# Tail block of the GNN layer (last 392 output nodes): new host column order, two half-width final loads, and a per-half scale, flip and finish chain

A Trainium2 kernel in raw Bass, reviewed for correctness before it was run.

## The reference

~~~python
import numpy as np
import jax
import jax.numpy as jnp
def _softmax(x, axis=-1):
    return jax.nn.softmax(x, axis=axis)
def _gelu(x):
    return jax.nn.gelu(x, approximate=True)
def _silu(x):
    return jax.nn.silu(x)
def _sigmoid(x):
    return jax.nn.sigmoid(x)
def _layernorm(x, axis=-1, eps=1e-05):
    m = jnp.mean(x, axis=axis, keepdims=True)
    v = jnp.var(x, axis=axis, keepdims=True)
    return (x - m) / jnp.sqrt(v + eps)
def _scatter_add(tgt, idx, src, axis=0):
    return tgt.at[idx].add(src)
def _segment_sum(src, seg, n):
    return jax.ops.segment_sum(src, seg, n)
kernel_name = 'mk_adj_preln_d1_adj_r2_53883b'
def setup_inputs(seed: int=0):
    np.random.seed(seed)
    _w = jnp.asarray
    def _rec_inputs():
        import jax
        import jax.numpy as jnp
        _gk = jax.random.key(seed)
        x = 8.953e-05 + 1 * jax.random.normal(jax.random.fold_in(_gk, 1), (5000, 64), jnp.float32)
        _w = (1.0 + jnp.arange(5000, dtype=jnp.float32)) ** (-0.5)
        _w = _w / _w.mean()
        _pij = jnp.clip(0.0032 * _w[:, None] * _w[None, :], 0.0, 1.0)
        _a = jax.random.uniform(jax.random.fold_in(_gk, 2), (5000, 5000)) < _pij
        _a = jnp.logical_or(_a, jnp.eye(5000, dtype=bool))
        _af = _a.astype(jnp.float32)
        _af = _af * jax.random.uniform(jax.random.fold_in(_gk, 3), (5000, 5000), jnp.float32, 0.05, 1)
        adj = _af
        return (x, adj)
    x, adj = _rec_inputs()
    def _L0_gnn_setup():
        import jax, jax.numpy as jnp
        import numpy as np
        N = 5000
        F = 64
        H = 64
        EPS = 1e-07
        key = jax.random.key(seed)
        k1, k2, k3, k4, k5 = jax.random.split(key, 5)
        x = jax.random.normal(k1, (N, F), dtype=jnp.float32)
        adj_matrix = jax.random.uniform(k2, (N, N), dtype=jnp.float32)
        num_neighbors = jax.random.uniform(k3, (N,), dtype=jnp.float32)
        fc_w = jax.random.normal(k4, (H, 2 * F), dtype=jnp.float32) / np.sqrt(2 * F)
        fc_b = jax.random.normal(k5, (H,), dtype=jnp.float32) * 0.01
        return {'x': x, 'adj_matrix': adj_matrix, 'num_neighbors': num_neighbors, 'fc_w': fc_w, 'fc_b': fc_b}
    _L0_gnn_all = _L0_gnn_setup()
    _L0_gnn_in = {k: v for k, v in _L0_gnn_all.items() if k in ('num_neighbors', 'fc_w', 'fc_b')}
    del _L0_gnn_all
    return {'x': x, 'adj': adj, 'L0_gnn_num_neighbors': _L0_gnn_in['num_neighbors'], 'L0_gnn_fc_w': _L0_gnn_in['fc_w'], 'L0_gnn_fc_b': _L0_gnn_in['fc_b']}
def reference(x, adj, L0_gnn_num_neighbors, L0_gnn_fc_w, L0_gnn_fc_b):
    import jax
    import jax.numpy as jnp
    def _L0_gnn_ref(x, adj_matrix, num_neighbors, fc_w, fc_b):
        import jax, jax.numpy as jnp
        import numpy as np
        N = 5000
        F = 64
        H = 64
        EPS = 1e-07
        neighbors = adj_matrix @ x
        neighbors = neighbors / (num_neighbors[:, None] + EPS)
        self_and_neighbor = jnp.concatenate([x, neighbors], axis=-1)
        out = self_and_neighbor @ fc_w.T + fc_b
        return jax.nn.relu(out)
    h = jnp.maximum(_layernorm(x, axis=-1), 0.0)
    x = x + _L0_gnn_ref(h, adj, L0_gnn_num_neighbors, L0_gnn_fc_w, L0_gnn_fc_b)
    return x
_drawn_inputs = setup_inputs
def setup_inputs(seed=0):
    import zlib
    import numpy as np
    out = dict(_drawn_inputs(seed))
    spreads = {}
    factors = {}
    for name, (base, spread) in spreads.items():
        noise = np.random.default_rng([zlib.crc32(name.encode()), seed]).standard_normal(out[name].shape)
        drawn = base * np.exp(spread * noise) if base else spread * noise
        out[name] = jnp.asarray(drawn.astype(out[name].dtype))
    for name, factor in factors.items():
        out[name] = (out[name] * factor).astype(out[name].dtype)
    return out
~~~

## The kernel before

This version passed the check below.

~~~python
from contextlib import ExitStack
import numpy as np
import concourse.bass as bass
from concourse import mybir
ALU = mybir.AluOpType
ACT = mybir.ActivationFunctionType
F32 = mybir.dt.float32
AX_X = mybir.AxisListType.X
LANES = 128
BLOCK = 512
RUN = BLOCK // LANES
HALF = 64
RAW = 32768
LANDINGS = 24
REM_STEP = 4
REM_GAP = 8
LN_EPS = 1e-5
DIV_EPS = 1e-7
P = 512
GROUPS = [(0, 5, 0), (5, 4, 3), (9, 1, 5)]
ALIGN = 1
BANK_BLOCKS = (0, 2, 4, 5, 7, 9)
STEPS = [(4, 4, 4, 4, 4, 4, 4, 4, 4, 4), (4, 4, 4, 4, 4, 4, 4, 2, 2, 1), (4, 4, 4, 4, 4, 4, 4, 2, 2, 1)]
RING = [(12, 0), (16, 4), (82, 62)]
def gnn_layer(nc, x, adj_groups, num_neighbors, fc_t, fc_b, out):
    N, F = x.shape
    assert F == HALF
    CH = N // LANES
    REM = N - CH * LANES
    TILES = CH + 1
    FULL = CH // RUN
    TAIL_RUN = CH - FULL * RUN
    TAIL0 = FULL * BLOCK
    REM0 = CH * LANES
    ROWS = FULL * RUN
    SIDE = (N - TAIL0) // 2
    LAST_LANES = SIDE // 2
    PAD0 = LAST_LANES // 32 * 32
    assert 0 < REM <= 32 and TAIL_RUN == RUN - 1 and TILES % (2 * RUN) == 0 and FULL % 2 and 4 * LAST_LANES == N - TAIL0
    G = len(GROUPS)
    BT = 2 * RUN
    SETS = TILES // BT
    PAIRS = FULL // 2
    LAST = PAIRS + 1
    ALONE = [n - m for m, n in zip(BANK_BLOCKS, BANK_BLOCKS[1:])].index(1)
    WIDTH = [v.shape[1] for v in adj_groups]
    WIDEST = max(WIDTH) // BLOCK
    def banks(g):
        return range(GROUPS[g][2], GROUPS[g + 1][2] if g + 1 < G else LAST + 1)
    def sides(g, b):
        w = SIDE if b == LAST else BLOCK // 2 if b == ALONE else BLOCK
        c = (BANK_BLOCKS[b] - GROUPS[g][0]) * BLOCK
        return [(0, c, w), (1, c + w, w)]
    LOADS = []
    for g in range(G):
        for m in range(FULL + 1):
            n = RUN if m < FULL else TAIL_RUN
            LOADS += [(g, m, i, min(n, i + STEPS[g][m])) for i in range(0, n, STEPS[g][m])]
    FIRST_LOAD = [[ld[0] for ld in LOADS].index(g) for g in range(G)]
    def place(n):
        g, m, i0, _ = LOADS[n]
        return (RING[g][1] + m * RUN + i0) % RING[g][0] * WIDTH[g]
    def place_end(n):
        return place(n) + (LOADS[n][3] - LOADS[n][2]) * WIDTH[LOADS[n][0]]
    def loads_before(n):
        over = [k + 1 for k in range(n) if place(k) < place_end(n) and place(n) < place_end(k)]
        return max(over + [n - LANDINGS + 1, 0])
    assert max(place_end(n) for n in range(len(LOADS))) <= RAW
    TURN_AFTER = {(0, 3): 1, (0, 7): 2, (0, 13): 3, (0, 21): 4}
    WEIGH_AFTER = {(0, 5): 1, (0, 11): 2, (0, 19): 3, (0, 27): 4}
    SPREAD_AFTER = (0, 38)
    REM_AFTER = {(0, 33): 0, (1, 15): 1, (1, 23): 2}
    FLIP_AFTER = {(1, 7): 0, (1, 9): 1, (1, 11): 2, (2, 9): 3, (2, 13): 4}
    PRELOAD_AFTER = (1, 19)
    LN_OPS = 8
    REM_LOADS = [sum(1 + (w % (2 * BLOCK) > 0) for w in WIDTH[:g + 1]) for g in range(G - 1)]
    with ExitStack() as ctx:
        def sb(name, shape, dt=F32):
            return ctx.enter_context(nc.sbuf_tensor(name, shape, dt))
        def sem(name):
            return ctx.enter_context(nc.semaphore(name))
        raw = sb("raw", [LANES, RAW])
        adj_rem = sb("adj_rem", [LANES, WIDEST, BLOCK + REM_GAP])
        x_sb = sb("x_sb", [LANES, TILES, F])
        out_sb = sb("out_sb", [LANES, TILES, F])
        g_sb = sb("g_sb", [LANES, TILES, F])
        cen = sb("cen", [LANES, BT * F])
        h_pairs = [sb(f"h_pairs{i}", [LANES, BT * F]) for i in range(2)]
        adj_rem_last = h_pairs[1]
        ht = [sb(f"ht{i}", [LANES, BLOCK]) for i in range(2)]
        ht_rows = sb("ht_rows", [LANES, 2 * SIDE])
        ht_rem = sb("ht_rem", [LANES, LANES])
        rnn_bc = sb("rnn_bc", [LANES, SETS, BLOCK])
        sums = [sb(f"sums{i}", [LANES, BLOCK]) for i in range(2)]
        nn = sb("nn", [LANES, TILES])
        rnn = sb("rnn", [LANES, TILES])
        rnn_diag = [sb(f"rnn_diag{i}", [LANES, 2, BLOCK]) for i in range(2)]
        own_half = sb("own_half", [LANES, LANES])
        w_both = sb("w_both", [2 * F, 2, 2 * F])
        bias_row = sb("bias_row", [LANES, F])
        ones = sb("ones", [LANES, LANES])
        bias = sb("bias", [LANES, F])
        ident = sb("ident", [LANES, LANES])
        ident_twice = sb("ident_twice", [LANES, F])
        mean = sb("mean", [LANES, BT])
        var = sb("var", [LANES, BT])
        std = sb("std", [LANES, BT])
        rstd = sb("rstd", [LANES, BT])
        warm = sb("warm", [LANES, 1])
        acc = [ctx.enter_context(nc.psum_tensor(f"acc{b}", [LANES, BLOCK], F32)) for b in range(LAST)]
        turned = ctx.enter_context(nc.psum_tensor("turned", [LANES, BLOCK], F32))
        y = [ctx.enter_context(nc.psum_tensor(f"y{s}", [LANES, BLOCK], F32)) for s in range(2)]
        acc.append(turned)
        x_cleared = sem("x_cleared")
        x_loaded = [sem("x_loaded_main"), sem("x_loaded_last")]
        nn_cleared = sem("nn_cleared")
        nn_loaded = sem("nn_loaded")
        weights_cleared = sem("weights_cleared")
        weights_loaded = sem("weights_loaded")
        bias_cleared = sem("bias_cleared")
        bias_loaded = sem("bias_loaded")
        bias_spread = sem("bias_spread")
        bias_copied = sem("bias_copied")
        landed = [sem(f"landed{k}") for k in range(LANDINGS)]
        rem_loaded = sem("rem_loaded")
        rem_last_loaded = sem("rem_last_loaded")
        ln_dve = sem("ln_dve")
        ln_act = sem("ln_act")
        ident_cleared = sem("ident_cleared")
        ident_ready = sem("ident_ready")
        warm_ready = sem("warm_ready")
        rem_cleared = sem("rem_cleared")
        rnn_chain = sem("rnn_chain")
        diag_ready = sem("diag_ready")
        ones_ready = sem("ones_ready")
        halves_ready = sem("halves_ready")
        turned_done = sem("turned_done")
        turned_copied = sem("turned_copied")
        weighed = sem("weighed")
        g_copied = sem("g_copied")
        self_copied = sem("self_copied")
        spread_done = sem("spread_done")
        spread_copied = sem("spread_copied")
        load_used = sem("load_used")
        rem_used = sem("rem_used")
        scaled = sem("scaled")
        flipped = sem("flipped")
        summed = sem("summed")
        out_ready = sem("out_ready")
        stored = sem("stored")
        last_stored = sem("last_stored")
        def flat(v):
            return v.rearrange("p t f -> p (t f)")
        def blocks(v, m0, m1):
            return v[:, 0:ROWS, :].rearrange("p (i m) f -> p i (m f)", m=FULL)[:, :, m0 * F:m1 * F]
        def tail(v):
            return v[0:LAST_LANES, ROWS:TILES, :].rearrange("p (s i) f -> p s (i f)", s=2)
        def tail_nodes(v):
            return v[TAIL0:N, :].rearrange("(s p i) f -> p s (i f)", s=2, i=2)
        def tail_half(v, i):
            return v[0:LAST_LANES, ROWS:TILES, :].rearrange("p (s i) f -> p i s f", s=2)[:, i, :, :]
        def split(v):
            return v.rearrange("p (i k) -> p i k", i=RUN)
        def tile_major(v, r=RUN):
            return v.rearrange("k (p i) -> k i p", i=r)
        def halves(v):
            return v.rearrange("p (s c) -> p s c", s=2)
        def weighed_tiles(i):
            return y[i // 2][:, i % 2 * 4 * F:(i % 2 + 1) * 4 * F]
        def weighed_parts(k, part):
            return y[k][:].rearrange("p (i s q f) -> p i s q f", i=2, s=2, q=2)[:, :, :, part, :]
        def bcast(v):
            return v.unsqueeze(2).to_broadcast([LANES, v.shape[1], F])
        def loaded(n):
            return landed[n % LANDINGS], 16 * (n // LANDINGS) + 16
        block = ctx.enter_context(nc.Block())
        @block.sync
        def _(sp):
            def load(n):
                g, m, i0, i1 = LOADS[n]
                w = WIDTH[g]
                if loads_before(n):
                    sp.wait_ge(load_used, loads_before(n))
                r = RUN if m < FULL else TAIL_RUN
                rows = adj_groups[g][m * BLOCK:m * BLOCK + r * LANES, 0:w].rearrange("(p i) c -> p (i c)", i=r)
                sp.dma_start(raw[:, place(n):place_end(n)], rows[:, i0 * w:i1 * w]).then_inc(loaded(n)[0], 16)
            def load_x(k):
                r = slice(ROWS // 2 * k, ROWS // 2 * (k + 1))
                sp.dma_start(x_sb[:, r, :], x[0:TAIL0, :].rearrange("(p r) f -> p r f", r=ROWS)[:, r, :]
                             ).then_inc(x_loaded[0], 16)
            load_x(0)
            load_x(1)
            sp.dma_start(tail(x_sb)[0:PAD0], tail_nodes(x)[0:PAD0]).then_inc(x_loaded[1], 16)
            sp.wait_ge(weights_cleared, 1)
            for s in range(2):
                k = slice(s * F, (s + 1) * F)
                sp.dma_start(w_both[k, s, :].rearrange("r (k c) -> r k c", k=2), fc_t.rearrange("(k r) c -> r k c", k=2)
                             ).then_inc(weights_loaded, 16)
            for n in range(len(LOADS)):
                load(n)
            sp.wait_ge(out_ready, LAST)
            sp.dma_start(out[0:TAIL0, :].rearrange("(p r) f -> p (r f)", r=ROWS), flat(out_sb[:, 0:ROWS, :])
                         ).then_inc(stored, 16)
            sp.wait_ge(stored, 16)
        @block.gpsimd
        def _(pool):
            nc.gpsimd.memset(ident[:], 0.0).then_inc(ident_cleared, 1)
            pool.wait_ge(ident_cleared, 1)
            nc.gpsimd.affine_select(out=ident[:], in_=ident[:], compare_op=ALU.not_equal, fill=1.0, base=0,
                                    pattern=[[-1, LANES]], channel_multiplier=1).then_inc(ident_ready, 1)
            nc.gpsimd.memset(bias_row[:], 0.0).then_inc(bias_cleared, 1)
            nc.gpsimd.memset(ones[:], 1.0).then_inc(bias_cleared, 1)
            nc.gpsimd.memset(adj_rem[:], 0.0).then_inc(rem_cleared, 1)
            nc.gpsimd.memset(ht_rem[:], 0.0).then_inc(rem_cleared, 1)
            nc.gpsimd.memset(own_half[:], 0.0).then_inc(ones_ready, 1)
            pool.wait_ge(ones_ready, 1)
            for s in range(2):
                k = slice(s * HALF, (s + 1) * HALF)
                nc.gpsimd.memset(own_half[k, k], 1.0).then_inc(ones_ready, 1)
            pool.wait_ge(ones_ready, 3)
            pool.wait_ge(turned_done, SETS - 1)
            nc.gpsimd.memset(adj_rem_last[:], 0.0).then_inc(rem_cleared, 1)
        @block.scalar
        def _(act):
            def load_rem(g):
                w = WIDTH[g]
                if g:
                    act.wait_ge(rem_used, 1)
                else:
                    act.wait_ge(rem_cleared, 2)
                rows = adj_groups[g][REM0:N, 0:w]
                lanes = slice(0, REM * REM_STEP, REM_STEP)
                k = w // (2 * BLOCK) * 2
                act.dma_start(adj_rem[lanes, 0:k, 0:BLOCK],
                              rows[:, 0:k * BLOCK].rearrange("r (k c) -> r k c", k=k)).then_inc(rem_loaded, 16)
                if w > k * BLOCK:
                    act.dma_start(halves(adj_rem[lanes, k, :])[:, :, 0:BLOCK // 2],
                                  rows[:, k * BLOCK:w].rearrange("r (s c) -> r s c", s=2)).then_inc(rem_loaded, 16)
                if g == 1:
                    act.wait_ge(rem_cleared, 3)
                    act.dma_start(halves(adj_rem_last[lanes, :])[:, :, 0:SIDE],
                                  adj_groups[G - 1][REM0:N, :].rearrange("r (s c) -> r s c", s=2)).then_inc(rem_last_loaded, 16)
            def load_few():
                act.wait_ge(bias_cleared, 1)
                act.dma_start(bias_row[0:1, :], fc_b.rearrange("(a f) -> a f", a=1)).then_inc(bias_loaded, 16)
                act.wait_ge(x_cleared, 1)
                act.dma_start(tail(x_sb)[PAD0:LAST_LANES], tail_nodes(x)[PAD0:LAST_LANES]).then_inc(x_loaded[1], 16)
            def load_counts():
                act.wait_ge(nn_cleared, 1)
                act.dma_start(nn[:, 0:ROWS], num_neighbors[0:TAIL0].rearrange("(p r) -> p r", r=ROWS)
                              ).then_inc(nn_loaded, 16)
                act.dma_start(nn[0:LAST_LANES, ROWS:TILES].rearrange("p (s i) -> p s i", s=2),
                              num_neighbors[TAIL0:N].rearrange("(s p i) -> p s i", s=2, i=2)).then_inc(nn_loaded, 16)
            def ln_square(b):
                act.wait_ge(ln_dve, LN_OPS * b + 3)
                nc.scalar.activation(sums[0][:], cen[:], ACT.Square).then_inc(ln_act, 1)
            def ln_std(b):
                act.wait_ge(ln_dve, LN_OPS * b + 5)
                nc.scalar.activation(std[:], var[:], ACT.Sqrt).then_inc(ln_act, 1)
            def copy_turned(b):
                act.wait_ge(turned_done, b + 1)
                if b >= 2:
                    act.wait_ge(weighed, b - 1)
                if b == SETS - 1:
                    for s in range(2):
                        k = turned[HALF:LANES, :].rearrange("k (s i p) -> k s p i", s=2, i=2)[:, s, 0:LAST_LANES, :]
                        nc.scalar.activation(ht_rows[HALF:LANES, s * SIDE:(s + 1) * SIDE].rearrange("k (p i) -> k p i", i=2),
                                             k, ACT.Copy)
                    nc.scalar.activation(
                        ht_rem[HALF:LANES, 0:REM * REM_STEP].rearrange("k (p i z) -> k p i z", i=2, z=REM_STEP)[:, :, :, 0],
                        k[:, LAST_LANES - REM // 2:LAST_LANES, :], ACT.Copy)
                nc.scalar.activation(ht[b % 2][:], turned[:], ACT.Copy).then_inc(turned_copied, 1)
            def copy_g(b):
                act.wait_ge(weighed, b + 1)
                to = g_sb[:, BT * b:BT * (b + 1), :].rearrange("p (s i) f -> p i s f", s=2)
                for k in range(2):
                    nc.scalar.activation(to[:, 2 * k:2 * k + 2, :, :], weighed_parts(k, 1), ACT.Copy).then_inc(g_copied, 1)
            def copy_spread(b):
                act.wait_ge(spread_done, b + 1)
                w = BLOCK if b != ALONE else BLOCK // 2 + SIDE
                nc.scalar.activation(rnn_bc[:, b, 0:w], y[b % 2][:, 0:w], ACT.Copy).then_inc(spread_copied, 1)
            act.wait_ge(warm_ready, 1)
            nc.scalar.activation(std[:, 0:1], warm[:], ACT.Sqrt)
            load_few()
            for b in range(SETS):
                ln_square(b)
                ln_std(b)
                if b == 0:
                    copy_turned(0)
                else:
                    copy_g(b - 1)
                    copy_turned(b)
                if b == 1:
                    load_counts()
                    load_rem(0)
            copy_g(SETS - 1)
            for b in range(SETS):
                copy_spread(b)
            load_rem(1)
            act.wait_ge(out_ready, LAST + 1)
            act.dma_start(tail_nodes(out), tail(out_sb)).then_inc(last_stored, 16)
            act.wait_ge(last_stored, 16)
        @block.vector
        def _(dve):
            nc.vector.memset(warm[:], 1.0).then_inc(warm_ready, 1)
            nc.vector.memset(x_sb[PAD0:LANES, ROWS:TILES, :], 0.0).then_inc(x_cleared, 1)
            nc.vector.memset(w_both[:], 0.0).then_inc(weights_cleared, 1)
            nc.vector.memset(nn[:], 1.0).then_inc(nn_cleared, 1)
            def parts(b):
                if b < PAIRS:
                    rows = x_sb[:, 0:ROWS, :].rearrange("p (i m) f -> p i m f", m=FULL)[:, :, 2 * b:2 * b + 2, :]
                    return [(rows, lambda v: v.rearrange("p (i s) -> p i s", s=2),
                             lambda v: v.rearrange("p (i s f) -> p i s f", s=2, f=F))]
                both = [x_sb[:, FULL - 1:ROWS:FULL, :], x_sb[:, ROWS:TILES, :]]
                return [(both[s], lambda v, s=s: v.rearrange("p (i s) -> p s i", s=2)[:, s, :],
                         lambda v, s=s: v.rearrange("p (i s f) -> p s i f", s=2, f=F)[:, s, :, :]) for s in range(2)]
            def normalize(b):
                base = LN_OPS * b
                dve.wait_ge(x_loaded[0], 32)
                if b == SETS - 1:
                    dve.wait_ge(x_loaded[1], 32)
                for rows, narrow, wide in parts(b):
                    last = nc.vector.tensor_reduce(narrow(mean[:]), rows, AX_X, ALU.add)
                last.then_inc(ln_dve, 1)
                dve.wait_ge(ln_dve, base + 1)
                nc.vector.tensor_scalar(mean[:], mean[:], 1.0 / F, None, ALU.mult).then_inc(ln_dve, 1)
                dve.wait_ge(ln_dve, base + 2)
                for rows, narrow, wide in parts(b):
                    m = narrow(mean[:])
                    last = nc.vector.tensor_tensor(wide(cen[:]), rows, m.unsqueeze(len(m.shape)).to_broadcast(list(rows.shape)),
                                                   ALU.subtract)
                last.then_inc(ln_dve, 1)
                dve.wait_ge(ln_act, 2 * b + 1)
                nc.vector.tensor_reduce(var[:], sums[0][:].rearrange("p (t f) -> p t f", f=F), AX_X, ALU.add
                                        ).then_inc(ln_dve, 1)
                dve.wait_ge(ln_dve, base + 4)
                nc.vector.tensor_scalar(var[:], var[:], 1.0 / F, LN_EPS, ALU.mult, ALU.add).then_inc(ln_dve, 1)
                dve.wait_ge(ln_act, 2 * b + 2)
                nc.vector.reciprocal(rstd[:], std[:]).then_inc(ln_dve, 1)
                dve.wait_ge(ln_dve, base + 6)
                c = cen[:].rearrange("p (t f) -> p t f", f=F)
                nc.vector.tensor_tensor(c, c, bcast(rstd[:]), ALU.mult).then_inc(ln_dve, 1)
                dve.wait_ge(ln_dve, base + 7)
                if b >= 2:
                    dve.wait_ge(turned_done, b - 1)
                nc.vector.tensor_scalar(h_pairs[b % 2][:], cen[:], 0.0, None, ALU.max).then_inc(ln_dve, 1)
            def add_bias(b):
                if b == 0:
                    dve.wait_ge(bias_spread, 1)
                    nc.vector.tensor_copy(bias[:], acc[SETS - 1][:, 0:F]).then_inc(bias_copied, 1)
                    dve.wait_ge(bias_copied, 1)
                for k in range(2):
                    dve.wait_ge(g_copied, 2 * b + k + 1)
                    for s in range(2):
                        m = 2 * b + s
                        to = blocks(out_sb, m, m + 1) if m < FULL else out_sb[:, ROWS:TILES, :]
                        last = nc.vector.tensor_tensor(to[:, 2 * k:2 * k + 2, :], weighed_parts(k, 0)[:, :, s, :],
                                                       bias[:].unsqueeze(1).to_broadcast([LANES, 2, F]), ALU.add)
                    last.then_inc(self_copied, 1)
            def invert_neighbors():
                dve.wait_ge(nn_loaded, 32)
                nc.vector.tensor_scalar(nn[:], nn[:], DIV_EPS, None, ALU.add).then_inc(rnn_chain, 1)
                dve.wait_ge(rnn_chain, 1)
                nc.vector.reciprocal(rnn[:], nn[:]).then_inc(rnn_chain, 1)
            def expand(b):
                dve.wait_ge(rnn_chain, 2)
                if b >= 2:
                    dve.wait_ge(spread_done, b - 1)
                m = BANK_BLOCKS[b]
                to = rnn_diag[b % 2]
                if b != ALONE:
                    shape = [LANES, RUN, LANES]
                    for s in range(2):
                        last = nc.vector.tensor_tensor(split(to[:, s, :]), ident[:].unsqueeze(1).to_broadcast(shape),
                                                       rnn[:, m + s:ROWS:FULL].unsqueeze(2).to_broadcast(shape), ALU.mult)
                else:
                    dve.wait_ge(halves_ready, 1)
                    shape = [LANES, RUN, F]
                    nc.vector.tensor_tensor(split(to[:, 0, 0:BLOCK // 2]), ident_twice[:].unsqueeze(1).to_broadcast(shape),
                                            rnn[:, m:ROWS:FULL].unsqueeze(2).to_broadcast(shape), ALU.mult)
                    shape = [LANES, RUN, LAST_LANES]
                    last = nc.vector.tensor_tensor(split(to[:, 1, 0:2 * SIDE]),
                                                   ident[:, 0:LAST_LANES].unsqueeze(1).to_broadcast(shape),
                                                   rnn[:, ROWS:TILES].unsqueeze(2).to_broadcast(shape), ALU.mult)
                last.then_inc(diag_ready, 1)
            def prepare_halves():
                dve.wait_ge(ident_ready, 1)
                nc.vector.tensor_tensor(ident_twice[:], ident[:, 0:F], ident[:, F:2 * F], ALU.add).then_inc(halves_ready, 1)
                dve.wait_ge(ln_dve, LN_OPS * SETS)
                nc.vector.memset(cen[:], 0.0).then_inc(halves_ready, 1)
            def wait_sums(g, b):
                dve.wait_ge(load_used, (FIRST_LOAD + [len(LOADS)])[g + 1])
                dve.wait_ge(spread_copied, SETS)
            def scale(g, b):
                wait_sums(g, b)
                if b >= 2:
                    dve.wait_ge(flipped, b - 1)
                nc.vector.tensor_tensor(split(sums[b % 2][:]), tile_major(acc[b][:]), split(rnn_bc[:, b, :]),
                                        ALU.mult).then_inc(scaled, 1)
            def scale_alone(g):
                wait_sums(g, ALONE)
                dve.wait_ge(halves_ready, 2)
                for s in range(2):
                    k = slice(s * HALF, (s + 1) * HALF)
                    last = nc.vector.tensor_tensor(split(cen[k, :])[:, :, s * HALF:(s + 1) * HALF],
                                                   tile_major(acc[ALONE][k, 0:BLOCK // 2]),
                                                   split(rnn_bc[k, ALONE, 0:BLOCK // 2]), ALU.mult)
                last.then_inc(scaled, 1)
            def scale_last(g):
                wait_sums(g, LAST)
                dve.wait_ge(flipped, LAST)
                for i in range(2):
                    nc.vector.tensor_tensor(sums[0][:, i * LAST_LANES:(i + 1) * LAST_LANES],
                                            tile_major(acc[LAST][:, 0:SIDE], 2)[:, i, :],
                                            rnn_bc[:, ALONE, BLOCK // 2 + i * LAST_LANES:BLOCK // 2 + (i + 1) * LAST_LANES],
                                            ALU.mult).then_inc(scaled, 1)
            def finish(b):
                m0, m1 = BANK_BLOCKS[b], BANK_BLOCKS[b + 1]
                o, to_add = blocks(out_sb, m0, m1), blocks(x_sb, m0, m1)
                dve.wait_ge(flipped, b + 1)
                nc.vector.tensor_tensor(o, split(y[b % 2][:, 0:RUN * F * (m1 - m0)]), o, ALU.add).then_inc(summed, 1)
                dve.wait_ge(summed, b + 1)
                nc.vector.scalar_tensor_tensor(o, o, 0.0, to_add, ALU.max, ALU.add).then_inc(out_ready, 1)
            def finish_last():
                for i in range(2):
                    dve.wait_ge(flipped, LAST + i + 1)
                    done = nc.vector.scalar_tensor_tensor(
                        tail_half(out_sb, i), acc[i][0:LAST_LANES, 0:2 * F].rearrange("p (s f) -> p s f", s=2), 0.0,
                        tail_half(x_sb, i), ALU.max, ALU.add)
                done.then_inc(out_ready, 1)
            normalize(0)
            normalize(1)
            add_bias(0)
            normalize(2)
            add_bias(1)
            normalize(3)
            add_bias(2)
            normalize(4)
            invert_neighbors()
            add_bias(3)
            prepare_halves()
            add_bias(4)
            for b in range(SETS):
                expand(b)
            for g in range(G - 1):
                for b in banks(g):
                    if b == ALONE:
                        scale_alone(g)
                    else:
                        scale(g, b)
                for b in banks(g):
                    finish(b)
            scale_last(G - 1)
            finish_last()
        @block.tensor
        def _(pe):
            def turn(b):
                pe.wait_ge(ln_dve, LN_OPS * (b + 1))
                if b:
                    pe.wait_ge(turned_copied, b)
                for i in range(RUN):
                    c = slice(i * LANES, (i + 1) * LANES)
                    last = nc.tensor.transpose(turned[:, c], h_pairs[b % 2][:, c], ident[:])
                last.then_inc(turned_done, 1)
            def weigh(b):
                pe.wait_ge(turned_copied, b + 1)
                if b:
                    pe.wait_ge(self_copied, 2 * b)
                apart = b == SETS - 1
                w = 3 * F if apart else 4 * F
                for i in range(RUN):
                    c = i * LANES
                    last = nc.tensor.matmul(weighed_tiles(i)[:, 0:w], ht[b % 2][:, c:c + LANES], flat(w_both[:])[:, 0:w],
                                            start=True, stop=True)
                    if apart:
                        h = ht_rows[F:LANES, i:REM0 - TAIL0:TAIL_RUN] if i < TAIL_RUN else ht_rem[F:LANES, :]
                        last = nc.tensor.matmul(weighed_tiles(i)[:, w:4 * F], h, w_both[F:LANES, 1, F:2 * F],
                                                start=True, stop=True)
                last.then_inc(weighed, 1)
            def spread(b):
                if b < 2:
                    pe.wait_ge(self_copied, 2 * SETS)
                else:
                    pe.wait_ge(spread_copied, b - 1)
                pe.wait_ge(diag_ready, b + 1)
                if b == ALONE:
                    nc.tensor.matmul(y[b % 2][:, 0:BLOCK // 2], own_half[:], rnn_diag[b % 2][:, 0, 0:BLOCK // 2],
                                     start=True, stop=True)
                for s in range(2):
                    k = slice(s * HALF, (s + 1) * HALF)
                    c, r = slice(0, BLOCK), rnn_diag[b % 2][:, s, :]
                    if b == ALONE:
                        c = slice(BLOCK // 2, BLOCK // 2 + SIDE)
                        r = rnn_diag[b % 2][:, 1, s * SIDE:(s + 1) * SIDE]
                    last = nc.tensor.matmul(y[b % 2][k, c], ones[:, 0:HALF], r, start=True, stop=True,
                                            tile_position=(0, s * HALF))
                last.then_inc(spread_done, 1)
            def multiply(n, i):
                g, m, i0, i1 = LOADS[n]
                t = m * RUN + i
                c = place(n) + (i - i0) * WIDTH[g]
                for b in banks(g):
                    for s, c0, width in sides(g, b):
                        last = nc.tensor.matmul(acc[b][s * HALF:(s + 1) * HALF, 0:width], g_sb[:, t, :],
                                                raw[:, c + c0:c + c0 + width], start=g < G - 1 and t == 0, stop=t == CH - 1,
                                                tile_position=(0, s * HALF))
                if i == i1 - 1:
                    last.then_inc(load_used, 1)
            def remainder(g):
                if g < G - 1:
                    pe.wait_ge(rem_loaded, 16 * REM_LOADS[g])
                else:
                    pe.wait_ge(rem_last_loaded, 16)
                for b in banks(g):
                    for s, c0, width in sides(g, b):
                        if width == BLOCK:
                            k = adj_rem[:, c0 // BLOCK, 0:BLOCK]
                        else:
                            k = adj_rem[:, (c0 - s * width) // BLOCK, :] if b == ALONE else adj_rem_last[:]
                            k = halves(k)[:, s, 0:width]
                        last = nc.tensor.matmul(acc[b][s * HALF:(s + 1) * HALF, 0:width], g_sb[:, CH, :], k,
                                                start=g == G - 1, stop=False, tile_position=(0, s * HALF))
                last.then_inc(rem_used, 1)
            def flip(b):
                pe.wait_ge(scaled, b + 1)
                if b < 2:
                    pe.wait_ge(spread_copied, SETS)
                else:
                    pe.wait_ge(out_ready, b - 1)
                for i in range(RUN):
                    c = slice(i * LANES, (i + 1) * LANES)
                    if b != ALONE:
                        last = nc.tensor.transpose(y[b % 2][:, c], sums[b % 2][:, c], ident[:])
                    else:
                        last = nc.tensor.matmul(y[b % 2][:, i * F:(i + 1) * F], cen[:, c], ident_twice[:],
                                                start=True, stop=True)
                last.then_inc(flipped, 1)
            def preload_self():
                pe.wait_ge(scaled, 2)
                for i in range(2):
                    nc.tensor.matmul(acc[i][0:LAST_LANES, 0:2 * F].rearrange("p (s f) -> p s f", s=2),
                                     ident[0:LAST_LANES, 0:LAST_LANES], tail_half(out_sb, i), start=True, stop=False)
            def flip_last():
                for i in range(2):
                    pe.wait_ge(scaled, LAST + i + 1)
                    nc.tensor.matmul(acc[i][0:LAST_LANES, 0:2 * F], sums[0][:, i * LAST_LANES:(i + 1) * LAST_LANES],
                                     ident[:], start=False, stop=True).then_inc(flipped, 1)
            pe.wait_ge(bias_loaded, 16)
            pe.wait_ge(bias_cleared, 2)
            nc.tensor.matmul(acc[SETS - 1][:, 0:F], ones[:], bias_row[:], start=True, stop=True).then_inc(bias_spread, 1)
            pe.wait_ge(ident_ready, 1)
            turn(0)
            pe.wait_ge(weights_loaded, 32)
            weigh(0)
            for n in range(len(LOADS)):
                g, m, i0, i1 = LOADS[n]
                pe.wait_ge(*loaded(n))
                if n == FIRST_LOAD[1]:
                    pe.wait_ge(bias_copied, 1)
                for i in range(i0, i1):
                    at = (g, m * RUN + i)
                    if g == 0 and at[1] % BT == 0:
                        pe.wait_ge(g_copied, 2 * (at[1] // BT + 1))
                    multiply(n, i)
                    if at in TURN_AFTER:
                        turn(TURN_AFTER[at])
                    if at in WEIGH_AFTER:
                        weigh(WEIGH_AFTER[at])
                    if at == SPREAD_AFTER:
                        pe.wait_ge(ones_ready, 3)
                        for b in range(SETS):
                            spread(b)
                    if at in REM_AFTER:
                        remainder(REM_AFTER[at])
                    if at in FLIP_AFTER:
                        flip(FLIP_AFTER[at])
                    if at == PRELOAD_AFTER:
                        preload_self()
            flip_last()
def kernel(x, adj, L0_gnn_num_neighbors, L0_gnn_fc_w, L0_gnn_fc_b):
    import concourse.bacc as _bacc
    from concourse.bass_utils import run_bass_kernel_spmd as _run
    x = np.ascontiguousarray(x)
    n, f = x.shape
    whole = n // P * P
    order = np.concatenate([np.arange(whole).reshape(P, whole // P).T.ravel(), np.arange(whole, n)])
    adj_t = np.asarray(adj)[order][:, order].T
    arrays = {"x": x}
    for g, (first, tiles, _) in enumerate(GROUPS):
        part = adj_t[:, first * P:(first + tiles) * P]
        arrays[f"adj_group{g}"] = np.ascontiguousarray(np.pad(part, ((0, 0), (0, -part.shape[1] % ALIGN))))
    arrays["num_neighbors"] = np.ascontiguousarray(L0_gnn_num_neighbors)
    arrays["fc_t"] = np.ascontiguousarray(np.asarray(L0_gnn_fc_w).T)
    arrays["fc_b"] = np.ascontiguousarray(L0_gnn_fc_b)
    nc = _bacc.Bacc("TRN2", target_bir_lowering=False, num_devices=1)
    ap = {k: nc.dram_tensor(k, v.shape, mybir.dt.from_np(v.dtype), kind="ExternalInput").ap() for k, v in arrays.items()}
    out = nc.dram_tensor("out", (n, f), F32, kind="ExternalOutput").ap()
    gnn_layer(nc, ap["x"], [ap[f"adj_group{g}"] for g in range(len(GROUPS))], ap["num_neighbors"], ap["fc_t"],
              ap["fc_b"], out)
    r = _run(nc, [arrays], core_ids=[0])
    return r.results[0]["out"]
~~~

## The change

The last adjacency group covers 392 output nodes and its final three row tiles arrive last, so the closing work on those nodes is exposed. The change reorders that group's columns on the host so that the final rows come in two loads, each holding all three tiles for one half of the output nodes. Once the first half is complete, VectorE can scale it while TensorE is still multiplying the second half. The flip, the final add with relu and the tail views follow the new order, in which each half maps to two adjacent tiles of `out_sb` and `x_sb`.

~~~diff
--- before.py
+++ after.py
@@ -19,9 +19,9 @@
 P = 512
 GROUPS = [(0, 5, 0), (5, 4, 3), (9, 1, 5)]
 ALIGN = 1
 BANK_BLOCKS = (0, 2, 4, 5, 7, 9)
-STEPS = [(4, 4, 4, 4, 4, 4, 4, 4, 4, 4), (4, 4, 4, 4, 4, 4, 4, 2, 2, 1), (4, 4, 4, 4, 4, 4, 4, 2, 2, 1)]
+STEPS = [(4, 4, 4, 4, 4, 4, 4, 4, 4, 4), (4, 4, 4, 4, 4, 4, 4, 2, 2, 1), (4, 4, 4, 4, 4, 4, 4, 2, 2)]
 RING = [(12, 0), (16, 4), (82, 62)]
 def gnn_layer(nc, x, adj_groups, num_neighbors, fc_t, fc_b, out):
     N, F = x.shape
     assert F == HALF
@@ -54,15 +54,17 @@
     LOADS = []
     for g in range(G):
         for m in range(FULL + 1):
             n = RUN if m < FULL else TAIL_RUN
-            LOADS += [(g, m, i, min(n, i + STEPS[g][m])) for i in range(0, n, STEPS[g][m])]
+            n, step = n * WIDTH[g], (STEPS[g][m] * WIDTH[g] if (g, m) != (G - 1, FULL) else n * SIDE)
+            LOADS += [(g, m, i, min(n, i + step)) for i in range(0, n, step)]
+    HALF_RUN = TAIL_RUN * SIDE
     FIRST_LOAD = [[ld[0] for ld in LOADS].index(g) for g in range(G)]
     def place(n):
-        g, m, i0, _ = LOADS[n]
-        return (RING[g][1] + m * RUN + i0) % RING[g][0] * WIDTH[g]
+        g, m, c0, _ = LOADS[n]
+        return (RING[g][1] + m * RUN + c0 // WIDTH[g]) % RING[g][0] * WIDTH[g] + c0 % WIDTH[g]
     def place_end(n):
-        return place(n) + (LOADS[n][3] - LOADS[n][2]) * WIDTH[LOADS[n][0]]
+        return place(n) + LOADS[n][3] - LOADS[n][2]
     def loads_before(n):
         over = [k + 1 for k in range(n) if place(k) < place_end(n) and place(n) < place_end(k)]
         return max(over + [n - LANDINGS + 1, 0])
     assert max(place_end(n) for n in range(len(LOADS))) <= RAW
@@ -156,10 +158,10 @@
         def tail(v):
             return v[0:LAST_LANES, ROWS:TILES, :].rearrange("p (s i) f -> p s (i f)", s=2)
         def tail_nodes(v):
             return v[TAIL0:N, :].rearrange("(s p i) f -> p s (i f)", s=2, i=2)
-        def tail_half(v, i):
-            return v[0:LAST_LANES, ROWS:TILES, :].rearrange("p (s i) f -> p i s f", s=2)[:, i, :, :]
+        def tail_half(v, h):
+            return v[0:LAST_LANES, ROWS + 2 * h:ROWS + 2 * h + 2, :]
         def split(v):
             return v.rearrange("p (i k) -> p i k", i=RUN)
         def tile_major(v, r=RUN):
             return v.rearrange("k (p i) -> k i p", i=r)
@@ -176,15 +178,15 @@
         block = ctx.enter_context(nc.Block())
         @block.sync
         def _(sp):
             def load(n):
-                g, m, i0, i1 = LOADS[n]
+                g, m, c0, c1 = LOADS[n]
                 w = WIDTH[g]
                 if loads_before(n):
                     sp.wait_ge(load_used, loads_before(n))
                 r = RUN if m < FULL else TAIL_RUN
                 rows = adj_groups[g][m * BLOCK:m * BLOCK + r * LANES, 0:w].rearrange("(p i) c -> p (i c)", i=r)
-                sp.dma_start(raw[:, place(n):place_end(n)], rows[:, i0 * w:i1 * w]).then_inc(loaded(n)[0], 16)
+                sp.dma_start(raw[:, place(n):place_end(n)], rows[:, c0:c1]).then_inc(loaded(n)[0], 16)
             def load_x(k):
                 r = slice(ROWS // 2 * k, ROWS // 2 * (k + 1))
                 sp.dma_start(x_sb[:, r, :], x[0:TAIL0, :].rearrange("(p r) f -> p r f", r=ROWS)[:, r, :]
                              ).then_inc(x_loaded[0], 16)
@@ -296,9 +298,9 @@
             copy_g(SETS - 1)
             for b in range(SETS):
                 copy_spread(b)
             load_rem(1)
-            act.wait_ge(out_ready, LAST + 1)
+            act.wait_ge(out_ready, LAST + 2)
             act.dma_start(tail_nodes(out), tail(out_sb)).then_inc(last_stored, 16)
             act.wait_ge(last_stored, 16)
         @block.vector
         def _(dve):
@@ -405,30 +407,27 @@
                     last = nc.vector.tensor_tensor(split(cen[k, :])[:, :, s * HALF:(s + 1) * HALF],
                                                    tile_major(acc[ALONE][k, 0:BLOCK // 2]),
                                                    split(rnn_bc[k, ALONE, 0:BLOCK // 2]), ALU.mult)
                 last.then_inc(scaled, 1)
-            def scale_last(g):
-                wait_sums(g, LAST)
+            def scale_last(h):
+                c = slice(h * LAST_LANES, (h + 1) * LAST_LANES)
+                dve.wait_ge(load_used, len(LOADS) - 1 + h)
+                dve.wait_ge(spread_copied, SETS)
                 dve.wait_ge(flipped, LAST)
-                for i in range(2):
-                    nc.vector.tensor_tensor(sums[0][:, i * LAST_LANES:(i + 1) * LAST_LANES],
-                                            tile_major(acc[LAST][:, 0:SIDE], 2)[:, i, :],
-                                            rnn_bc[:, ALONE, BLOCK // 2 + i * LAST_LANES:BLOCK // 2 + (i + 1) * LAST_LANES],
-                                            ALU.mult).then_inc(scaled, 1)
+                nc.vector.tensor_tensor(sums[0][:, c], acc[LAST][:, c],
+                                        rnn_bc[:, ALONE, BLOCK // 2 + h * LAST_LANES:BLOCK // 2 + (h + 1) * LAST_LANES],
+                                        ALU.mult).then_inc(scaled, 1)
             def finish(b):
                 m0, m1 = BANK_BLOCKS[b], BANK_BLOCKS[b + 1]
                 o, to_add = blocks(out_sb, m0, m1), blocks(x_sb, m0, m1)
                 dve.wait_ge(flipped, b + 1)
                 nc.vector.tensor_tensor(o, split(y[b % 2][:, 0:RUN * F * (m1 - m0)]), o, ALU.add).then_inc(summed, 1)
                 dve.wait_ge(summed, b + 1)
                 nc.vector.scalar_tensor_tensor(o, o, 0.0, to_add, ALU.max, ALU.add).then_inc(out_ready, 1)
-            def finish_last():
-                for i in range(2):
-                    dve.wait_ge(flipped, LAST + i + 1)
-                    done = nc.vector.scalar_tensor_tensor(
-                        tail_half(out_sb, i), acc[i][0:LAST_LANES, 0:2 * F].rearrange("p (s f) -> p s f", s=2), 0.0,
-                        tail_half(x_sb, i), ALU.max, ALU.add)
-                done.then_inc(out_ready, 1)
+            def finish_last(h):
+                dve.wait_ge(flipped, LAST + h + 1)
+                nc.vector.scalar_tensor_tensor(tail_half(out_sb, h), acc[h][0:LAST_LANES, 0:2 * F].rearrange("p (s f) -> p s f", s=2),
+                                               0.0, tail_half(x_sb, h), ALU.max, ALU.add).then_inc(out_ready, 1)
             normalize(0)
             normalize(1)
             add_bias(0)
             normalize(2)
@@ -449,10 +448,12 @@
                     else:
                         scale(g, b)
                 for b in banks(g):
                     finish(b)
-            scale_last(G - 1)
-            finish_last()
+            for h in range(2):
+                scale_last(h)
+            for h in range(2):
+                finish_last(h)
         @block.tensor
         def _(pe):
             def turn(b):
                 pe.wait_ge(ln_dve, LN_OPS * (b + 1))
@@ -490,23 +491,31 @@
                     k = slice(s * HALF, (s + 1) * HALF)
                     c, r = slice(0, BLOCK), rnn_diag[b % 2][:, s, :]
                     if b == ALONE:
                         c = slice(BLOCK // 2, BLOCK // 2 + SIDE)
-                        r = rnn_diag[b % 2][:, 1, s * SIDE:(s + 1) * SIDE]
+                        r = rnn_diag[b % 2][:, 1, 0:2 * SIDE].rearrange("k (h s p) -> k s h p", h=2, s=2)[:, s, :, :]
                     last = nc.tensor.matmul(y[b % 2][k, c], ones[:, 0:HALF], r, start=True, stop=True,
                                             tile_position=(0, s * HALF))
                 last.then_inc(spread_done, 1)
             def multiply(n, i):
-                g, m, i0, i1 = LOADS[n]
+                g, m, c0, c1 = LOADS[n]
                 t = m * RUN + i
-                c = place(n) + (i - i0) * WIDTH[g]
+                c = place(n) + i * WIDTH[g] - c0
                 for b in banks(g):
                     for s, c0, width in sides(g, b):
                         last = nc.tensor.matmul(acc[b][s * HALF:(s + 1) * HALF, 0:width], g_sb[:, t, :],
                                                 raw[:, c + c0:c + c0 + width], start=g < G - 1 and t == 0, stop=t == CH - 1,
                                                 tile_position=(0, s * HALF))
-                if i == i1 - 1:
+                if (i + 1) * WIDTH[g] == c1:
                     last.then_inc(load_used, 1)
+            def multiply_half(n, h):
+                for i in range(TAIL_RUN):
+                    for s in range(2):
+                        c = place(n) + i * SIDE + s * LAST_LANES
+                        last = nc.tensor.matmul(acc[LAST][s * HALF:(s + 1) * HALF, h * LAST_LANES:(h + 1) * LAST_LANES],
+                                                g_sb[:, FULL * RUN + i, :], raw[:, c:c + LAST_LANES],
+                                                start=False, stop=i == TAIL_RUN - 1, tile_position=(0, s * HALF))
+                last.then_inc(load_used, 1)
             def remainder(g):
                 if g < G - 1:
                     pe.wait_ge(rem_loaded, 16 * REM_LOADS[g])
                 else:
@@ -536,15 +545,15 @@
                                                 start=True, stop=True)
                 last.then_inc(flipped, 1)
             def preload_self():
                 pe.wait_ge(scaled, 2)
-                for i in range(2):
-                    nc.tensor.matmul(acc[i][0:LAST_LANES, 0:2 * F].rearrange("p (s f) -> p s f", s=2),
-                                     ident[0:LAST_LANES, 0:LAST_LANES], tail_half(out_sb, i), start=True, stop=False)
+                for h in range(2):
+                    nc.tensor.matmul(acc[h][0:LAST_LANES, 0:2 * F], ident[0:LAST_LANES, 0:LAST_LANES],
+                                     flat(tail_half(out_sb, h)), start=True, stop=False)
             def flip_last():
-                for i in range(2):
-                    pe.wait_ge(scaled, LAST + i + 1)
-                    nc.tensor.matmul(acc[i][0:LAST_LANES, 0:2 * F], sums[0][:, i * LAST_LANES:(i + 1) * LAST_LANES],
+                for h in range(2):
+                    pe.wait_ge(scaled, LAST + h + 1)
+                    nc.tensor.matmul(acc[h][0:LAST_LANES, 0:2 * F], sums[0][:, h * LAST_LANES:(h + 1) * LAST_LANES],
                                      ident[:], start=False, stop=True).then_inc(flipped, 1)
             pe.wait_ge(bias_loaded, 16)
             pe.wait_ge(bias_cleared, 2)
             nc.tensor.matmul(acc[SETS - 1][:, 0:F], ones[:], bias_row[:], start=True, stop=True).then_inc(bias_spread, 1)
@@ -552,13 +561,16 @@
             turn(0)
             pe.wait_ge(weights_loaded, 32)
             weigh(0)
             for n in range(len(LOADS)):
-                g, m, i0, i1 = LOADS[n]
+                g, m, c0, c1 = LOADS[n]
                 pe.wait_ge(*loaded(n))
+                if n >= len(LOADS) - 2:
+                    multiply_half(n, n - len(LOADS) + 2)
+                    continue
                 if n == FIRST_LOAD[1]:
                     pe.wait_ge(bias_copied, 1)
-                for i in range(i0, i1):
+                for i in range(c0 // WIDTH[g], c1 // WIDTH[g]):
                     at = (g, m * RUN + i)
                     if g == 0 and at[1] % BT == 0:
                         pe.wait_ge(g_copied, 2 * (at[1] // BT + 1))
                     multiply(n, i)
@@ -587,8 +599,13 @@
     adj_t = np.asarray(adj)[order][:, order].T
     arrays = {"x": x}
     for g, (first, tiles, _) in enumerate(GROUPS):
         part = adj_t[:, first * P:(first + tiles) * P]
+        if g == len(GROUPS) - 1:
+            lanes = part.shape[1] // 4
+            part = part.reshape(n, 2, lanes, 2).transpose(0, 3, 1, 2).reshape(n, 4 * lanes)
+            runs = part[whole:whole + 3 * LANES].reshape(LANES, 3, 2, 2, lanes).transpose(0, 3, 1, 2, 4)
+            part[whole:whole + 3 * LANES] = runs.reshape(3 * LANES, 4 * lanes).copy()
         arrays[f"adj_group{g}"] = np.ascontiguousarray(np.pad(part, ((0, 0), (0, -part.shape[1] % ALIGN))))
     arrays["num_neighbors"] = np.ascontiguousarray(L0_gnn_num_neighbors)
     arrays["fc_t"] = np.ascontiguousarray(np.asarray(L0_gnn_fc_w).T)
     arrays["fc_b"] = np.ascontiguousarray(L0_gnn_fc_b)
~~~

## The check

The check is the build for the chip, then a run in the instruction-level simulator with its race detector on. The run must end, and the outputs must be finite and agree with the reference within bounds. The ways it can end:

A. it passes
B. a data race: two accesses to the same memory (SBUF, PSUM or DRAM) that nothing orders, a PSUM bank conflict among them
C. a semaphore race: a wait that different increments can meet, or an increment or clear that is not ordered with a wait and can change what the wait sees
D. deadlock or hang: instructions wait on each other for ever, whether the build finds the cycle, the simulator stops, or the run times out
E. NaN or inf turns up in an output or on the way
F. wrong values: finite, but they differ from the reference by more than the check allows
G. a read of memory that was never written or still holds another tile's data, or an access out of bounds
H. the build refuses the kernel: no space, an operand or instruction that the hardware rules do not allow, or a check of the builder such as low-precision accumulation
I. the chip stops the program with an error

## The review, before the run

Constants: N=5000, CH=39, FULL=9, TAIL_RUN=3, SIDE=196, LAST_LANES=98, LAST=5, WIDTH=[2560, 2048, 392].

**Loads.** The right side of `n, step = ...` uses the old `n`. For (2,9) this gives step 3·196=588 and n=1176, so two loads. `STEPS[2][9]` is never evaluated. There are 10+14+13=37 loads. `place(35)` is 16·392=6272 and `place(36)` is 17·392+196=6860, contiguous. `loads_before` still derives overlaps from real ranges. In `multiply`, `c` is computed before the inner loop shadows `c0`, and `c1` survives. Safe.

**Host layout.** Column s·196+2p+i becomes i·196+s·98+p. The PSUM partition half is now i, and column h·98+p is node 4608+196h+2p+i. Rows 4608..4991 are repacked per lane as (h, tile, side, p), matching `place(n) + i * SIDE + s * LAST_LANES`. Rows 4992..4999 keep the plain order that `remainder(2)` reads. The transposed reshape copies, so the assignment into `part` is harmless.

**Reciprocals.** `rnn_diag` holds (h, i, p) in its 392 columns. `"k (h s p) -> k s h p"` with `[:, s]` yields h·98+p for side s, as `scale_last` needs. The moving operand is [128,2,98] against a flat [64,196] output. The counts agree, and only a strict shape check would object.

**Tail views.** `tail_half(v, h)` covers tiles 36+2h and 37+2h, i.e. (i f), matching the transposed (side, f) columns in `acc[h]`. Preload and `flip_last` agree.

**Counts.**
- `load_used` reaches 37; `scale_last` waits for 36 and then 37.
- `scaled` is 5 after the earlier banks, then 6 and 7; `flip_last` waits for 6 and 7.
- `flipped` follows the same pattern.
- `out_ready` reaches 7, matching `LAST + 2`. SP's wait for 5 is met by the five `finish` calls, in VectorE order.
- `FLIP_AFTER`, `REM_AFTER` and `PRELOAD_AFTER` have no key in tiles 36..38 of group 2, so `continue` skips nothing.

**SBUF reuse.** `sums[0]` is protected by `dve.wait_ge(flipped, LAST)`. The two halves use disjoint columns.

**Accumulation bits.** `remainder(2)` starts both sides over all 196 columns. Everything after it uses `start=False`, so each half accumulates properly. On the chip the first half's `stop` does not disturb the second.

**PSUM bank of `acc[LAST]`: the least trusted place.** Both halves live in the one bank `turned`. `multiply_half(35, 0)` writes columns 0:98 on partitions 0–127 and raises `load_used` to 36. This releases VectorE at `dve.wait_ge(load_used, len(LOADS) - 1 + h)`, and it reads `acc[LAST][:, c]` at 0:98 on all 128 partitions.

Meanwhile TensorE waits only for `loaded(36)`. It then runs six matmuls into columns 98:196 of the same bank and all four quadrants. Nothing makes it wait for `scaled` ≥ 6 before that; its first such wait is in `flip_last`, after those matmuls. Nor does VectorE wait for load 36. So a VectorE read and a TensorE write of one bank × quadrant are unordered.

The columns are disjoint, but the Trainium skill's PSUM page says collisions go by bank and quadrant, not by address, and that disjoint columns still collide. The old `scale_last` waited through `wait_sums` for every load, so PE had left the bank. The rest of the kernel keeps engines apart by bank: `add_bias` waits per bank on `g_copied`, and the two flipped halves go to `acc[0]` and `acc[1]`. No line closes this overlap.

The main doubt is whether the detector works by bank or only by bytes; by bytes, this pair would pass.

A 0.17, B 0.70, C 0.01, D 0.01, E 0.01, F 0.03, G 0.01, H 0.05, I 0.01

Forecast: B

## The result

The version failed with a data race.

~~~text
PsumBankConflict: PSUM bank conflict (core 0): PE WRITE(turned) and the earlier DVE READ(turned) both use PSUM bank 5, partitions 0-31, and nothing orders them: the earlier instruction is DVE instruction #98 and engine PE is only synchronized with DVE instructions through #93. Two engines may not access one 2048-byte PSUM bank within the same 32-partition quadrant at the same time, reads included and whether or not their bytes overlap (here partitions 0-127 on DVE and 0-63 on PE): the bank is one single-ported RAM per partition and the hardware does not arbitrate. On trn2 the NEFF runs to completion and NRT reports TRAINIUM_NC_ERROR_TYPE_PSUM_COLLISION (NRT_EXEC_COMPLETED_WITH_ERR, code 1004), a colliding read can return corrupted data and a colliding Activation or DVE write is mostly dropped; measured for every pairing of a PE write, an Activation read or write and a DVE read or write in one block, clean across quadrants and across banks. Order the two with a semaphore wait, or put them on different banks. (neuron-cc's scheduler fences such pairs, in a pass concourse does not run; Tile serializes the accesses to each PSUM bank.)
Prior Instruction I-426 : DVE TensorTensor wait:S[flipped]>=5 out=[dt.float32@sums0_set:[[512, 128], [1, 98]]] in=[dt.float32@turned_set:[[512, 128], [1, 98]], dt.float32@rnn_bc_set+1280:[[2560, 128], [1, 98]]] op=AluOpType.mult  update:S[scaled]++1
Current Instruction I-1085 :  PE Matmult wait:S[landed12]>=32 out=[dt.float32@turned_set+98:[[512, 64], [1, 98]]] in=[dt.float32@raw_set+6860:[[32768, 128], [1, 98]], dt.float32@g_sb_set+2304:[[2560, 128], [1, 64]]] start_tensor_calc=False stop_tensor_calc=False tile_size=(128, 64) tile_position=(0, 0) 
~~~

## Why

**The fault.** The change starts the closing scale after the first of two last loads, while both halves of the output nodes still sit in one PSUM bank. `acc.append(turned)` makes `acc[LAST]` that bank. `multiply_half` writes `h * LAST_LANES:(h + 1) * LAST_LANES` of it: columns 0:98 for the first half and 98:196 for the second.

**Order of events.** There are 10 + 14 + 13 = 37 loads, so the last two are numbers 35 and 36.

1. TensorE runs `multiply_half(35, 0)`. Its last matmul raises `load_used` to 36.
2. VectorE enters `scale_last(0)`. Its wait `dve.wait_ge(load_used, len(LOADS) - 1 + h)` asks for 36, and `flipped` ≥ 5 was reached in the earlier flips. It then reads `acc[LAST][:, c]`, columns 0:98 on 128 partitions.
3. TensorE goes to load 36. It waits only at `pe.wait_ge(*loaded(n))`, then writes columns 98:196 of the same bank.

The tool message fits each step. The VectorE instruction writes `sums0`, reads `turned` from column 0 with width 98 and waits for `S[flipped]>=5`, which is `scale_last(0)`. The matmul waits for `S[landed12]>=32`: 36 % 24 = 12 and 16·1 + 16 = 32, so this is load 36. Its source is `raw` at 6860, which is `place(36)` = 17·392 + 196. Its output is column 98 on partitions 0–63, so it is the first matmul of that call (`i` = 0, `s` = 0).

The counts "#98" and "#93" also fit. TensorE's last wait that VectorE satisfies before this point is in `flip(4)`, which needs `scaled` ≥ 5. That increment comes from `scale(1, 4)`. VectorE then issues two instructions in `finish(3)` and two in `finish(4)`, and the fifth is `scale_last(0)`: 93 + 5 = 98. TensorE's next wait on `scaled` is in `flip_last`, after the second `multiply_half`.

The columns are disjoint, but the check goes by bank and 32-partition quadrant. The old `scale_last` called `wait_sums(g, LAST)`, which waited for all loads, so TensorE had finished with the bank before the read.

**Smallest repair (not run).** **Smallest repair of this conflict (not run).** In `scale_last`, wait for every load:

`dve.wait_ge(load_used, len(LOADS))`

The 37th increment sits on TensorE's last write to `turned`. `flip_last` then writes only `acc[0]` and `acc[1]`. This is a real ordering, not a way of quieting the check, and no cycle arises because the second `multiply_half` waits for nothing from VectorE. It gives up the overlap of the first scale with the last matmuls.

A wait `pe.wait_ge(scaled, LAST + 1)` before the second `multiply_half` would also order the pair (not run). It stalls TensorE instead.

To keep the overlap, the second half could accumulate in another bank (or on other 32-partition quadrants of this one, which the message calls clean). All eight banks are taken, but `acc[ALONE]` looks free. `flip(2)` waits for `scaled` ≥ 3 before `remainder(2)` opens the last group, and nothing later reads that bank. Every group 2 matmul and its remainder would then have to be split by half (not run).

**Unrelated lines.** The host reordering, the two-load split, the `spread` view, `tail_half` and the `out_ready` count do not by themselves cause this message; the first repair leaves them as they are.

**Not settled.** The run stopped at this conflict, so the new layout's output values were never compared. The message shows a missing order. It does not show how many cycles the two accesses would share.

## On a chip

Yes, it would do harm whenever the two accesses coincide: the Trainium skill's PSUM page reports that a TensorE write and a VectorE read on one bank and quadrant raise `PSUM_COLLISION` (status 1004) even at disjoint columns, and that the colliding read mostly returns wrong data. Here those data go through `sums[0]` into the last output nodes. That the two can coincide in time in this kernel rests on the code alone, which lets TensorE proceed as soon as load 36 has landed; no chip run is shown.

## The review in hindsight

The review was right. The step that decided it was looking past the disjoint columns: "Both halves live in the one bank `turned`". It then asked what held TensorE back, and answered "Nothing makes it wait for `scaled` ≥ 6 before that; its first such wait is in `flip_last`, after those matmuls". The tool names exactly this pair: the `scale_last` read of columns 0:98 and the load-36 matmul into column 98.

The comparison with the old `wait_sums`, which waited for every load, showed what the change had removed. The doubt left open, "whether the detector works by bank or only by bytes", was a fair one, and the message answers it: by bank and quadrant, whether or not the bytes overlap.

The review allowed for a strict shape check refusing the new `spread` operand. The run reached the last load's matmuls, which follow `spread` in TensorE's order, so that view was not refused. No step of the review is shown wrong.

## What to carry to other kernels

When a wait is relaxed so that one engine can start on part of a PSUM result, list every later access by other engines to the same bank, not only to the same columns. Simultaneous accesses to disjoint columns of one bank and quadrant still collide, so check that the parts lie in separate banks or separate quadrants, or that a semaphore orders the engines. Check both directions: the reader's wait shows which writes are finished, but something must also hold the writer's next instruction back until the read is done.
